# A change to a kernel

A Trainium2 kernel in raw Bass. Each change is traced through the code before it is run; then its result is given, and at the end why.

## The inputs

From the reference program:

~~~python
kernel_name = 'mk_recurrent_d2_jaxref_r8_f5b4fe'
~~~

The reference program's inputs, by name, type and shape:

~~~text
L0_attn_hidden_states: float32 [8, 256, 256]
L0_attn_Wq: float32 [3072, 256]
L0_attn_Wk: float32 [3072, 256]
L0_attn_Wv: float32 [2048, 256]
L0_attn_Wo: float32 [256, 2048]
L0_ffn_wq_gate: int32 [704, 256]
L0_ffn_s_gate: float32 [704]
L0_ffn_wq_up: int32 [704, 256]
L0_ffn_s_up: float32 [704]
L0_ffn_wq_down: int32 [256, 704]
L0_ffn_s_down: float32 [256]
L1_attn_w_qkv: float32 [768, 256]
L1_attn_q_norm_w: float32 [16]
L1_attn_k_norm_w: float32 [16]
L1_attn_w_proj: float32 [256, 256]
L1_attn_b_proj: float32 [256]
L1_ffn_router_w: float32 [8, 256]
L1_ffn_gate_w: float32 [8, 256, 176]
L1_ffn_up_w: float32 [8, 256, 176]
L1_ffn_down_w: float32 [8, 176, 256]
L1_ffn_s_gate_w: float32 [256, 352]
L1_ffn_s_gate_b: float32 [352]
L1_ffn_s_up_w: float32 [256, 352]
L1_ffn_s_up_b: float32 [352]
L1_ffn_s_down_w: float32 [352, 256]
L1_ffn_s_down_b: float32 [256]
~~~

## The kernel

This version passes the check below. Parts that the changes do not touch are left out, as marked.

~~~python
from contextlib import ExitStack
import math
import concourse.bass as bass
from concourse import mybir
F32 = mybir.dt.float32
F32R = mybir.dt.float32r
I32 = mybir.dt.int32
ALU = mybir.AluOpType
ACT = mybir.ActivationFunctionType
AX = mybir.AxisListType
P = 128
D = 256
KC = D // P
NTOK, SEQ, BATCH = 2048, 256, 8
# ... lines 15 to 23 left out
HT = 6
HREST = HID - (HT - 1) * P
H1, D1 = 16, 16
E, I1 = 8, 176
# ... lines 28 to 36 left out
TB = SEQ // P
# ... lines 38 to 41 left out
LINE, OFF = 16, 4
# ... lines 43 to 45 left out
NST = NG * NSTEP
# ... lines 47 to 54 left out
class Names:
    def __init__(self, nc, ctx, prefix):
        self.nc, self.ctx, self.prefix = nc, ctx, prefix
    def sb(self, name, shape, dt=F32, shift=0):
        size = math.prod(shape[1:])
        whole = self.ctx.enter_context(self.nc.sbuf_tensor(self.prefix + name, [shape[0], -(-(size + shift) // LINE) * LINE], dt))
        flat = whole[:, shift:shift + size]
        if len(shape) == 2:
            return flat
        names = "abcdef"[:len(shape) - 1]
        return flat.rearrange(f"p ({' '.join(names)}) -> p {' '.join(names)}", **dict(zip(names[1:], shape[2:])))
    def ps(self, name, shape=(P, 512)):
        return self.ctx.enter_context(self.nc.psum_tensor(self.prefix + name, list(shape), F32))
    def sem(self, name):
        return self.ctx.enter_context(self.nc.semaphore(self.prefix + name))
class Shared:
    def __init__(self, nc, ctx):
# ... lines 72 to 78 stand in the diff
        self.wh, self.wl = n.sb("wh", [P, W_END], F32R), n.sb("wl", [P, W_END], F32R)
class Shared0:
    def __init__(self, nc, ctx):
        n = Names(nc, ctx, "s0_")
        self.tab = n.sb("tab", [P, 4, SEQ])
        self.xs = n.sb("xs", [P, 2, 2, KC, STEP], F32R)
class Shared1:
    def __init__(self, nc, ctx, sh):
        n = Names(nc, ctx, "s1_")
        self.w = sh.wh[:, 0:6 * D * KC].rearrange("p (q c n) -> p q c n", q=2, c=KC)
        self.pt = sh.wh[:, 6 * D * KC:W_END].rearrange("p (r q n) -> p r q n", r=2, q=2)
        self.wp = sh.wl[:, 0:2 * VB * D].rearrange("p (q a d) -> p q a d", q=2, a=VB)
        self.wgu = sh.wl[:, 2 * VG * D:W_END].rearrange("p (r q n) -> p r q n", r=3, q=2)
        self.xt = n.sb("x", [P, TB, D])
        self.stats, self.mv = n.sb("stats", [P, TB, 6]), n.sb("mv", [P, TB, 2])
# ... lines 94 to 114 left out
def stage_first(nc, a, sh, s0, xn_dram, g_dram, wgu_dram, wd_dram, w1_dram, wp_dram):
# ... lines 116 to 119 left out
    PIECES = [("g", i) for i in range(2)] + [("m", i) for i in range(MT)] + [("w", i) for i in range(KC)] + [("p", 0)]
    PIECES = [("g", 0), ("g", 1)] + [x for i in range(8) for x in (("m", i), ("g", i + 2))] + [("m", i) for i in range(8, MT)] \
# ... lines 122 to 128 left out
    with ExitStack() as ctx:
        n = Names(nc, ctx, "f_")
        x, ident, xs = sh.x1, sh.ident, s0.xs
# ... lines 132 to 136 left out
        scale = n.sb("scale", [P, HT, 2])
        sd = n.sb("sd", [P, D])
        act_g = n.sb("act_g", [P, 2, STEP])
        ones, table = n.sb("ones", [P, STEP], F32R), n.sb("table", [P, 1])
        hid = n.sb("hid", [P, NHID, 2, STEP], F32R, shift=OFF)
# ... lines 142 to 148 stand in the diff
        Y = [n.ps(f"down{i}") for i in range(2)]
        S = {s: n.sem(s) for s in ("ones_set", "table_set", "id_in", "own", "consts", "ve_ready", "rs_ready", "xn_ready", "turned", "xs_hi", "xs_lo",
                                   "scale_in", "sd_in", "padded", "w_hi", "w_lo", "d_hi", "d_lo", "nqk_raw", "up_full", "act_ready",
                                   "prod", "hid_hi", "hid_lo", "down_done", "y_ready", "y_act", "y_out",
# ... lines 153 to 170 left out
        with nc.Block() as block:
            @block.sync
            def _(sp):
# ... lines 174 to 205 left out
                sp.dma_start(scale[:, 0:HT - 1, :], scale_in).then_inc(S["scale_in"], 16)
                sp.dma_start(scale[0:HREST, HT - 1, :], scale_rest_in).then_inc(S["scale_in"], 16)
# ... lines 208 to 210 left out
                sp.dma_start(sd[:, :], sd_in.rearrange("(o n) -> o n", o=1).broadcast_to([P, D])).then_inc(S["sd_in"], 16)
                for to, name in ((nw, "norm_w"), (sh.bp, "b_proj"), (sh.db, "down_b"), (sh.rank, "rank")):
                    sp.dma_start(to[:, :], a[name].broadcast_to([P, to.shape[1]])).then_inc(S["const_in"], 16)
                sp.dma_start(rr[:, :, :], a["router"].rearrange("(c p) e -> p c e", p=P)).then_inc(S["const_in"], 16)
                sp.dma_start(sh.bias[:, :, :], a["shared_bias"].rearrange("t p i -> p t i")).then_inc(S["const_in"], 16)
# ... lines 216 to 242 left out
            def _(pool):
# ... lines 244 to 251 left out
                for K in range(L):
                    si, k = divmod(K, HT)
                    if k == 0 and si + 1 < NSTEP:
                        pow_x(si + 1)
                    for i in PIECE_AT.get(K, []):
                        raw_, hi, lo = piece(i)
                        pool.wait_ge(S["piece_hi"], i + 1)
# ... lines 259 to 265 stand in the diff
            @block.scalar
            def _(act):
                def weights_hi(k):
                    for i in range(2):
                        if k == 0:
                            act.wait_ge(w_in[i], 16)
                        act.activation(part(i, w[i][:, 0, :], k), part(i, raw[i][:, :], k), ACT.Copy, bias=-128.0).then_inc(S["w_hi"], 1)
                def down_hi(k):
                    if k == 0:
                        act.wait_ge(w_in[2], 32)
                    act.activation(part(2, w[2][:, 0, :], k), part(2, raw[2][:, :], k), ACT.Copy, bias=-128.0).then_inc(S["d_hi"], 1)
                def xs_hi(si):
# ... lines 278 to 281 left out
                    for c in range(KC):
                        act.wait_ge(S["turned"], KC * si + c + 1)
                        act.activation(xs[:, slot, 0, c, :], T[c][:, :], ACT.Copy).then_inc(S["xs_hi"], 1)
# ... lines 285 to 296 left out
                for K in range(L):
# ... lines 298 to 301 left out
                    act.activation(act_g[:, K % 2, :], G[K % 2][:, :], ACT.Silu, scale=scale[:, k, 0:1]).then_inc(S["act_ready"], 1)
# ... lines 303 to 313 left out
                    act.activation(hid[:, K % NHID, 0, :], act_g[:, K % 2, :], ACT.Copy).then_inc(S["hid_hi"], 1)
                    for i in PIECE_AT.get(K, []):
# ... lines 316 to 319 left out
                        act.activation(hi, raw_, ACT.Copy).then_inc(S["piece_hi"], 1)
                    if K == 4:
                        act.wait_ge(S["const_in"], 96)
                        act.activation(sh.rw[:, 0, :, :], rr[:, :, :], ACT.Copy).then_inc(S["rw_hi"], 1)
                y_silu(NSTEP - 1)
            @block.vector
            def _(dve):
# ... lines 327 to 355 left out
                def xs_lo(si):
                    slot = STEPS[si] % 2
                    for c in range(KC):
                        dve.wait_ge(S["xs_hi"], KC * si + c + 1)
                        dve.tensor_tensor(xs[:, slot, 1, c, :], T[c][:, :], xs[:, slot, 0, c, :], ALU.subtract).then_inc(S["xs_lo"], 1)
# ... lines 361 to 370 left out
                def y_sum(si):
# ... lines 372 to 376 left out
                    for i in range(2):
                        dve.tensor_tensor(y[:, si % 2, i, :].rearrange("p (t d) -> p t d", t=2), Y[i][:, :].rearrange("p (t d) -> p t d", t=2),
                                          sd[:, :].unsqueeze(1).broadcast_to([P, 2, D]), ALU.mult).then_inc(S["y_ready"], 1)
# ... lines 380 to 382 left out
                dve.memset(scale[HREST:, HT - 1, :], 0.0).then_inc(S["padded"], 1)
# ... lines 384 to 390 left out
                for K in range(L):
# ... lines 392 to 413 left out
                    if K == 5:
                        dve.wait_ge(S["rw_hi"], 1)
                        dve.tensor_tensor(sh.rw[:, 1, :, :], rr[:, :, :], sh.rw[:, 0, :, :], ALU.subtract).then_inc(S["const_done"], 1)
                        dve.tensor_scalar(sh.half_bias[:, :], sh.bias[:, :, 0], 0.5, None, ALU.mult).then_inc(S["const_done"], 1)
# ... lines 418 to 473 left out
def stage_attention0(nc, a, sh, s0, l1, xn_dram, g_dram, w1_dram, wp_dram, wgu_dram):
    UN = 2 * HG
    N = NST * UN
# ... lines 477 to 486 left out
        before = [(FIRST[u], own)] if 0 <= own < NST else []
        after = []
# ... lines 489 to 522 left out
    with ExitStack() as ctx:
# ... lines 524 to 544 left out
        S = {s: n_.sem(s) for s in (
            "w_hi", "w_lo", "job_full", "job_free", "job_hi", "rot_add", "rot_hi", "rot_lo", "score_full",
            "max_ready", "exp_ready", "sum_inv", "norm_ready", "turn_full", "turn_hi", "turn_free", "pv_done", "out_hi",
            "out_free", "zeroed", "own", "half_ready", "gated", "merged")}
# ... lines 549 to 559 left out
        with nc.Block() as block:
# ... lines 561 to 643 left out
            def _(pool):
# ... lines 645 to 649 left out
                def rotate_lo(d, q, i):
                    r = rot[q]
                    pool.wait_ge(S["rot_hi"], 2 * d + i + 1)
                    pool.tensor_tensor(r[:, 0:2, :].bitcast(F32R), r[:, 0:2, :], r[:, 2:4, :],
                                       ALU.subtract).then_inc(S["rot_lo"], 1)
# ... lines 655 to 674 left out
                for st, u in SLOTS:
# ... lines 676 to 682 left out
                    if (st, u) in CHUNK_AT:
# ... lines 684 to 686 left out
                        pool.tensor_tensor(wl[:, at], raw[:, i % NRAW, :], wh[:, at], ALU.subtract).then_inc(S["w_lo"], 1)
# ... lines 688 to 693 left out
            def _(act):
                def job_hi(job):
                    name, _ = job
                    if name[0] in "qkv":
                        act.wait_ge(S["job_full"], JOB[job] + 1)
                        act.activation(target(job)[0], PJ[JOB[job] % NJ][:, :], ACT.Copy,
                                       scale=SCALE0 if name[0] == "q" else 1.0).then_inc(S["job_hi"], 1)
                def rot_hi(d, q, i):
                    act.wait_ge(S["rot_add"], 4 * d + 2 * i + 2)
                    act.activation(rot[q][:, 2:4, :].bitcast(F32R), rot[q][:, 0:2, :], ACT.Copy).then_inc(S["rot_hi"], 1)
# ... lines 704 to 711 left out
                def turn_hi(n):
# ... lines 713 to 715 left out
                    act.activation(pt[:, n % 2, 0, :], PT[:, :], ACT.Copy).then_inc(S["turn_hi"], 1)
                def out_hi(n):
                    act.wait_ge(S["pv_done"], n + 1)
                    act.activation(ot[:, 0, n // 2 % HG, :], PO[:, :], ACT.Copy).then_inc(S["out_hi"], 1)
# ... lines 720 to 742 left out
            def _(dve):
                dve.memset(sk[DR:P, 1, :, :].bitcast(F32), 0.0).then_inc(S["zeroed"], 1)
                def job_out(job):
                    name, d = job
                    bank, i = PJ[JOB[job] % NJ], int(name[-1])
                    if name[0] == "r":
                        q = name[1]
                        half = int(name[2])
# ... lines 751 to 770 left out
                    else:
# ... lines 772 to 776 left out
                        else:
                            dve.tensor_tensor(lo, bank[:, :], hi, ALU.subtract).then_inc(S["job_free"], 1)
# ... lines 779 to 783 left out
                def stats_x(m):
# ... lines 785 to 787 left out
                    stats_rows(dve, own, l1, sacc[:, m * TB:(m + 1) * TB, :]).then_inc(l1.ve_ready, 1)
                def norm_x(m):
                    dve.wait_ge(l1.rs_ready, m + 1)
                    root_rows(dve, own, l1)
                    norm_rows(dve, l1, sacc[:, m * TB:(m + 1) * TB, :]).then_inc(l1.xn_ready, 1)
                def rotate(d, q, i):
                    r = rot[q]
                    dve.wait_ge(S["job_free"], JOB[(f"r{q}1", d)] + 1)
                    dve.tensor_tensor(r[:, 0, :], r[:, 0, :], r[:, 2, :], ALU.subtract).then_inc(S["rot_add"], 1)
                    dve.tensor_tensor(r[:, 1, :], r[:, 1, :], r[:, 3, :], ALU.add).then_inc(S["rot_add"], 1)
                def rotate_lo(d, q, i):
                    r = rot[q]
                    dve.wait_ge(S["rot_hi"], 2 * d + i + 1)
                    dve.tensor_tensor(r[:, 0:2, :].bitcast(F32R), r[:, 0:2, :], r[:, 2:4, :],
                                       ALU.subtract).then_inc(S["rot_lo"], 1)
                for st, u in SLOTS:
# ... lines 804 to 813 left out
                    if 0 <= n - 2 < N and n % 2 == 1:
                        h = (n - 2) // 2
                        dve.wait_ge(S["out_hi"], h + 1)
                        dve.tensor_tensor(ot[:, 1, h % HG, :], PO[:, :], ot[:, 0, h % HG, :], ALU.subtract).then_inc(S["out_free"], 1)
# ... lines 818 to 822 left out
                    if 0 <= n < N:
                        dve.wait_ge(S["turn_hi"], n + 1)
                        dve.tensor_tensor(pt[:, n % 2, 1, :], PT[:, :], pt[:, n % 2, 0, :], ALU.subtract).then_inc(S["turn_free"], 1)
# ... lines 826 to 840 left out
            def _(pe):
# ... lines 842 to 872 left out
                def scores(n):
# ... lines 874 to 876 left out
                    if n == 0:
                        pe.wait_ge(S["zeroed"], 1)
# ... lines 879 to 913 left out
                for st, u in SLOTS:
# ... lines 915 to 922 left out
                    if n == N - 1:
                        pe.wait_ge(S["exp_ready"], N - 1)
# ... lines 925 to 929 left out
                    if n == N + 1:
                        rest(PS[(N - 2) % 2], 5)
                    for job in second:
                        do_job(job)
                    if 0 <= n - 1 < N:
                        values(n - 1)
                rest(PS[(N - 2) % 2], 9)
def stage_layer1(nc, sh, l1, wgu_dram, wd_dram, ct_dram, qs_dram, ks_dram, out):
    N = BATCH * H1
    L = MT * NSTEP
    NJ, NPS, NSTK, NGU, ND, NCB, NHID = 3, 1, 4, 3, 3, 3, 3
    PER_LOAD = 2
    SLOTS = range(-H1, N + 5)
    T, Q, V, S_, P_, LOG, CMB, GU, DH = 4, 12, 12, 4, 6, 20, 4, 12, 6
# ... lines 944 to 950 stand in the diff
        if b + 1 < BATCH and u in (0, 1, 5):
            jobs.append((("Q0", "Q1", None, None, None, "V")[u], b + 1))
        if u == 3 and b + 2 < BATCH:
# ... lines 954 to 956 left out
        if b + 1 < BATCH and u in X_AT(b + 1):
            jobs.append((f"X{X_AT(b + 1).index(u)}", b + 1))
# ... lines 959 to 964 left out
    PIECES = [x for K in range(L + 2) for x in (("g", K), ("G", K), ("D0", K - 2), ("u", K), ("U", K), ("D1", K - 2))
              if x[1] >= 0 and not (K >= L and x[1] == K)]
    ITEMS, left, credit = {}, list(PIECES), 0.0
    for n in SLOTS:
        ITEMS[n] = attn_jobs(n)
        if n >= -12:
            credit += (SLOT_GOAL - UNIT if n >= 0 else EARLY_GOAL) - sum(cost(j) for j in ITEMS[n])
            if left and left[0][0] in "GU":
                credit -= cost(left[0])
                ITEMS[n] = [left.pop(0)] + ITEMS[n]
# ... lines 975 to 981 stand in the diff
        behind = [i for i, x in enumerate(items) if i > first and x[0][0] not in "Dgu"]
        last = behind[2] if len(behind) > 2 else len(items)
        items[first:last] = [("l", s)] + items[first + 1:last] + [("L", s)]
# ... lines 985 to 991 stand in the diff
    MERGE_AT = {max(n + 2, 2 * H1 * (s + 1) + 6) + 2 * i: (s, i) for n, s in SUM_AT.items() for i in range(4)}
    def halves(n):
        k = (len(ITEMS[n]) + 1) // 2
        return ITEMS[n][:k], ITEMS[n][k:]
# ... lines 996 to 1008 left out
    CB_COUNT, at = [], [0] * NCB
# ... lines 1010 to 1012 left out
    with ExitStack() as ctx:
# ... lines 1014 to 1017 left out
        qk, sqr = n_.sb("qk", [P, 2, TB, D]), n_.sb("sqr", [P, 2, TB, D])
        ss, rq, tq, three_halves = (n_.sb(s, [P, 4 * H1]) for s in ("ss", "rq", "tq", "three_halves"))
        tqk = n_.sb("tqk", [P, 2, 2, 2, SEQ], F32R)
        zq, sk = n_.sb("zq", [P, 2, NSTK, SEQ], F32R), n_.sb("sk", [P, NSTK, SEQ], F32R, shift=OFF)
# ... lines 1022 to 1032 left out
        lg, eq, oh, oh2 = (n_.sb(s, [P, TT, E]) for s in ("lg", "eq", "oh", "oh2"))
        m1 = n_.sb("m1", [P, TT])
        ct = n_.sb("ct", [E, STEP])
# ... lines 1036 to 1042 left out
        gu_in = l1.gu_in
        zq_in, sk_in = ([n_.sem(f"{s}_in{i}") for i in range(NSTK // PER_LOAD)] for s in ("zq", "sk"))
        tqk_out = [n_.sem(f"tqk_out{i}") for i in range(2)]
        d_in, cb_in = ([n_.sem(f"{s}_in{i}") for i in range(3)] for s in ("d", "cb"))
# ... lines 1047 to 1053 stand in the diff
        def wait_free(engine, item):
            i = JOB[item]
            engine.wait_ge(job_free[i % NJ], i // NJ + 1)
        def wait_full(engine, item):
# ... lines 1058 to 1060 left out
        def stack_of(i):
            return i % (NSTK // PER_LOAD)
        def bank_of(item):
            return PJ[JOB[item] % NJ] if item in JOB else None
        def free_of(item):
            return job_free[JOB[item] % NJ]
        def tokens(m, t):
            at = (m % 2) * SEQ + t * P
# ... lines 1069 to 1071 left out
        with nc.Block() as block:
            @block.sync
            def _(sp):
# ... lines 1075 to 1096 left out
                def store_stack(m, half):
                    wait_free(sp, (f"X{half}", m))
                    for low in range(2):
                        sp.dma_start(qs_dram[m % 2, half, :, :, low].rearrange("h d p n -> (h d) p n"), tqk[:, half, 0, low, :].bitcast(F32))                           .then_inc(tqk_out[half], 16)
                        sp.dma_start(ks_dram[m % 2, half, :, low].rearrange("h d p n -> (d p) h n"), tqk[:, half, 1, low, :].bitcast(F32))                           .then_inc(tqk_out[half], 16)
                def load_stack(i):
# ... lines 1103 to 1107 left out
                    if pair >= NSTK:
                        sp.wait_ge(S["score_full"], 2 * (pair + PER_LOAD - NSTK))
                    half, j = divmod(p, 4)
                    for h in range(2):
                        own = qs_dram[m % 2, half, h, :, :, j:j + PER_LOAD].rearrange("d c p n -> (d c) (p n)")
                        for base in (64 * h, 64 * h + 32):
                            sp.dma_start(zq[base:base + 32, h, at, :].bitcast(F32).rearrange("k p n -> k (p n)"), own)                               .then_inc(zq_in[stack_of(i)], 16)
                    own = ks_dram[m % 2, half, :, :, :, j:j + PER_LOAD].rearrange("h c d p n -> (h c d) (p n)")
                    sp.dma_start(sk[:, at, :].bitcast(F32).rearrange("r p n -> r (p n)"),
                                  own.unsqueeze(1).broadcast_to([4 * D1, 2, PER_LOAD * SEQ])).then_inc(sk_in[stack_of(i)], 16)
# ... lines 1118 to 1155 left out
            def _(pool):
# ... lines 1157 to 1159 left out
                def root_rms(m, i):
                    if i == 0:
                        pool.wait_ge(S["ms_ready"], 2 * m + 2)
                    k = m * 12 + 4 * i
                    pool.tensor_tensor(tq[:, :], rq[:, :], rq[:, :], ALU.mult).then_inc(S["newton"], 1)
                    pool.wait_ge(S["newton"], k + 1)
                    pool.tensor_tensor(tq[:, :], tq[:, :], ss[:, :], ALU.mult).then_inc(S["newton"], 1)
                    pool.wait_ge(S["newton"], k + 2)
                    pool.tensor_tensor(tq[:, :], three_halves[:, :], tq[:, :], ALU.subtract).then_inc(S["newton"], 1)
                    pool.wait_ge(S["newton"], k + 3)
# ... lines 1170 to 1179 stand in the diff
                        pool.wait_ge(S["v_hi"], m + 1)
                    if m == 0 and a == 0:
                        pool.wait_ge(S["vp_zeroed"], 1)
# ... lines 1183 to 1188 left out
                def normalise(n):
                    pool.wait_ge(S["sum_inv"], n + 1)
                    e = pr[:, n % 3]
                    pool.tensor_tensor(e, e, ri[:, n % 3, :].unsqueeze(2).broadcast_to([P, 2, SEQ]), ALU.mult)\
                        .then_inc(S["norm_ready"], 1)
                def out_lo(k):
                    pool.wait_ge(S["out_hi"], k + 1)
                    pool.tensor_tensor(ot[:, 1, k % VB, :], os[:, k % VB, :], ot[:, 0, k % VB, :], ALU.subtract).then_inc(S["out_lo"], 1)
# ... lines 1197 to 1201 left out
                def hid_lo(K):
                    pool.wait_ge(S["hid_hi"], K + 1)
                    pool.tensor_tensor(hid[:, K % NHID, 1, :], ga[:, K % 2, :], hid[:, K % NHID, 0, :], ALU.subtract).then_inc(S["hid_lo"], 1)
# ... lines 1205 to 1212 left out
                    pool.wait_ge(S["gated"], 2 * s + i + 1)
                    pool.tensor_tensor(x1[:, at, :], x1[:, at, :], yy, ALU.add).then_inc(S["merged"], 1)
                pool.memset(three_halves[:, :], 1.5).then_inc(S["consts"], 1)
# ... lines 1216 to 1229 stand in the diff
                        spread(b, 3)
                    if u == 15 and 0 <= b + 1 and b + 3 < BATCH:
                        pow_x(b + 3)
# ... lines 1233 to 1235 left out
                    if 0 <= n + 1 < N:
# ... lines 1237 to 1247 left out
            def _(act):
                def job_out(item):
                    name, m = item
                    bank = bank_of(item)
                    if name == "T":
                        wait_full(act, item)
                        act.activation(xs[:, m // 2 % 2, 0, :, (m % 2) * SEQ:(m % 2 + 1) * SEQ],
                                       bank[:, :].rearrange("p (c n) -> p c n", c=KC), ACT.Copy).then_inc(S["xs_hi"], 1)
                    elif name == "V":
# ... lines 1257 to 1259 left out
                        act.activation(vc[:, 0].rearrange("p t h d -> p (t h d)"), bank[:, :], ACT.Copy).then_inc(S["v_hi"], 1)
                    elif name[0] == "Q":
                        wait_full(act, item)
                        if m >= 1:
                            act.wait_ge(S["ms_ready"], 2 * m)
                        act.activation(sqr[:, :, int(name[1]), :], bank[:, :].rearrange("p (r n) -> p r n", r=2), ACT.Square).then_inc(S["sq_ready"], 1)
                        if m >= 1 and name == "Q0":
                            wait_full(act, ("X1", m - 1))
                        act.activation(qk[:, :, int(name[1]), :], bank[:, :].rearrange("p (r n) -> p r n", r=2), ACT.Copy)\
                           .then_inc(free_of(item), 1)
                    elif name[0] == "X":
                        half = int(name[1])
# ... lines 1272 to 1278 stand in the diff
                            act.wait_ge(ct_stored[(m - 1) % 2], 16 * ((m - 1) // 2 + 1))
                        act.activation(ct[:, :], bank[0:E, :], ACT.Copy, scale=0.5).then_inc(free_of(item), 1)
                    elif name == "G":
# ... lines 1282 to 1287 left out
                        if is_shared(m):
# ... lines 1289 to 1291 left out
                            act.activation(gz[:, :], bank[:, :], ACT.Identity, bias=sh.half_bias[:, k:k + 1], scale=0.5)
                            act.activation(gt[:, m % 2, :], bank[:, :], ACT.Tanh, bias=sh.half_bias[:, k:k + 1], scale=0.5)\
                               .then_inc(free_of(item), 1)
                        else:
                            act.activation(gt[:, m % 2, :], bank[:, :], ACT.Tanh, scale=0.5).then_inc(S["tanh_ready"], 1)
# ... lines 1297 to 1304 left out
                def turn_hi(n):
# ... lines 1306 to 1308 left out
                    act.activation(pt[:, n % 2, 0, :], PT[:, :], ACT.Copy).then_inc(S["turn_hi"], 1)
                def out_low(g):
                    here, there = VHALF * (g % 2), VHALF * (1 - g % 2)
                    act.wait_ge(S["pv_done"], 4 * g + 4)
                    act.activation(ol[here:here + VHALF, :], PO[there:there + VHALF, 0:SEQ], ACT.Copy).then_inc(S["out_low"], 1)
                def out_hi(k):
# ... lines 1315 to 1317 left out
                    act.activation(ot[:, 0, k % VB, :], os[:, k % VB, :], ACT.Copy).then_inc(S["out_hi"], 1)
                def hid_hi(K):
# ... lines 1320 to 1325 left out
                    act.activation(hid[:, K % NHID, 0, :], ga[:, K % 2, :], ACT.Copy).then_inc(S["hid_hi"], 1)
                def y_tanh(s):
                    for i in range(2):
                        act.wait_ge(S["y_ready"], 2 * s + i + 1)
                        act.activation(yt[:, i, :], y[:, i, :], ACT.Tanh, scale=0.5).then_inc(S["y_tanh"], 1)
# ... lines 1331 to 1355 left out
            def _(dve):
# ... lines 1357 to 1361 left out
                def stats_x(m):
                    dve.wait_ge(l1.rs_ready, m)
                    stats_rows(dve, own, l1, x1[:, m * TB:(m + 1) * TB, :]).then_inc(l1.ve_ready, 1)
                def norm_x(m):
# ... lines 1366 to 1368 left out
                    norm_rows(dve, l1, x1[:, m * TB:(m + 1) * TB, :]).then_inc(l1.xn_ready, 1)
                def job_out(item):
                    name, m = item
                    bank = bank_of(item)
                    if name == "T":
                        at = slice((m % 2) * SEQ, (m % 2 + 1) * SEQ)
                        dve.wait_ge(S["xs_hi"], m + 1)
                        dve.tensor_tensor(xs[:, m // 2 % 2, 1, :, at], bank[:, :].rearrange("p (c n) -> p c n", c=KC),
                                          xs[:, m // 2 % 2, 0, :, at], ALU.subtract).then_inc(free_of(item), 1)
                    elif name == "V":
                        dve.wait_ge(S["v_hi"], m + 1)
                        dve.tensor_tensor(vc[:, 1].rearrange("p t h d -> p (t h d)"), bank[:, :],
                                          vc[:, 0].rearrange("p t h d -> p (t h d)"), ALU.subtract).then_inc(free_of(item), 1)
# ... lines 1382 to 1389 stand in the diff
                        wait_full(dve, item)
                        if s >= 2:
                            wait_merged(dve, s - 2)
                        dve.scalar_tensor_tensor(out=s1[:, s % 2, 2 * (m % 2) + t, :], in0=bank[:, 0:D], scalar=0.5, in1=sh.bp[:, :],
                                                 op0=ALU.mult, op1=ALU.add).then_inc(free_of(item), 1)
                    elif name == "L":
                        logits = bank[:, 0:TT * 2 * E].rearrange("p (t q e) -> p t q e", q=2, e=E)
# ... lines 1397 to 1399 left out
                        own(dve.tensor_reduce(m1[:, :], lg[:, :, :], AX.X, ALU.max))
                        dve.tensor_tensor(lg[:, :, :], lg[:, :, :], rows(m1[:, :]), ALU.subtract).then_inc(free_of(item), 1)
                    elif name == "G":
# ... lines 1403 to 1408 left out
                        else:
# ... lines 1410 to 1412 left out
                            dve.scalar_tensor_tensor(out=ga[:, m % 2, :], in0=gt[:, m % 2, :], scalar=1.0, in1=bank[:, :],
                                                     op0=ALU.add, op1=ALU.mult).then_inc(free_of(item), 1)
                    elif name == "U":
                        wait_full(dve, item)
                        if is_shared(m):
                            dve.wait_ge(S["gate_done"], shared_before(m) + 1)
                            dve.scalar_tensor_tensor(out=ga[:, m % 2, :], in0=bank[:, :], scalar=sh.bias[:, m % MT, 1:2],
                                                     in1=ga[:, m % 2, :], op0=ALU.add, op1=ALU.mult).then_inc(free_of(item), 1)
                        else:
                            wait_free(dve, ("G", m))
                            dve.tensor_tensor(ga[:, m % 2, :], ga[:, m % 2, :], bank[:, :], ALU.mult).then_inc(free_of(item), 1)
                def sum_squares(m, r):
                    q = (4, 8)[r]
                    at = slice(2 * H1 * r, 2 * H1 * (r + 1))
                    if r == 0:
                        dve.wait_ge(S["sq_ready"], (m + 1) * TB)
                        if m >= 1:
                            dve.wait_ge(S["newton"], 12 * m)
                    own(dve.tensor_reduce(by_head(ss, r, q), sqr[:, r].rearrange("p t (g d q) -> p (t g) q d", d=D1, q=q), AX.X, ALU.add))
                    own(dve.tensor_scalar(ss[:, at], ss[:, at], 0.5 / D1, RMS_EPS / 2, ALU.mult, ALU.add))
                    dve.tensor_scalar(rq[:, at].bitcast(I32), ss[:, at].bitcast(I32), -0.5, ROOT_BITS, ALU.mult, ALU.add)\
                       .then_inc(S["ms_ready"], 1)
                def scale_rows(m, r):
                    q = (4, 8)[r]
                    if r == 0:
                        dve.wait_ge(S["newton"], 12 * (m + 1))
                        for name in ("Q0", "Q1"):
                            wait_free(dve, (name, m))
                    own_rows = qk[:, r].rearrange("p t (g d q) -> p (t g) d q", d=D1, q=q)
                    dve.tensor_tensor(own_rows, own_rows, by_head(rq, r, q).unsqueeze(2).broadcast_to([P, 2 * H1 // q, D1, q]), ALU.mult)\
                       .then_inc(S[("q_scaled", "k_scaled")[r]], 1)
# ... lines 1444 to 1477 left out
                def y_sum(s):
                    for i in range(2):
# ... lines 1480 to 1482 left out
                        dve.tensor_tensor(y[:, i, :].rearrange("p (t d) -> p t d", t=2), Y[i][:, :].rearrange("p (t d) -> p t d", t=2),
                                          sh.db[:, :].unsqueeze(1).broadcast_to([P, 2, D]), ALU.add).then_inc(S["y_ready"], 1)
# ... lines 1485 to 1491 left out
                for n in SLOTS:
# ... lines 1493 to 1496 left out
                    if 0 <= n + 1 < N:
                        dve.wait_ge(S["score_full"], n + 2)
                        dve.tensor_reduce(nb[:, (n + 1) % 3, :], PS[(n + 1) % NPS][:, :].rearrange("p (t k) -> p t k", t=2), AX.X,
                                          ALU.max, negate=True).then_inc(S["max_ready"], 1)
                    if 0 <= n - 2 < N:
                        dve.wait_ge(S["turn_hi"], n - 1)
                        dve.tensor_tensor(pt[:, n % 2, 1, :], PT[:, :], pt[:, n % 2, 0, :], ALU.subtract).then_inc(S["turn_free"], 1)
# ... lines 1504 to 1510 left out
                        y_act(NSTEP - 1)
                    if 0 <= b + 1 and b + 3 < BATCH and u == 14:
                        stats_x(b + 3)
# ... lines 1514 to 1527 stand in the diff
                    for item in first:
                        job_out(item)
                    if 0 <= n + 1 < N:
# ... lines 1531 to 1543 left out
            def _(pe):
                def do_item(item):
                    name, m = item
                    if name[0] == "D":
                        half = int(name[1])
# ... lines 1549 to 1551 left out
                        if k == 0 and s >= 1:
                            pe.wait_ge(S["y_ready"], 2 * (s - 1) + half + 1)
# ... lines 1554 to 1566 left out
                    if name == "T":
                        pe.wait_ge(l1.xn_ready, m + 1)
                        for c in range(KC):
                            for t in range(TB):
                                i = pe.transpose(bank[:, c * SEQ + t * P:c * SEQ + (t + 1) * P], xt[:, t, c * P:(c + 1) * P], ident[:, :])
# ... lines 1572 to 1577 left out
                    elif name == "V":
                        for t in range(TB):
                            for c in range(KC):
                                i = product(pe, bank[:, t * D:(t + 1) * D], [xs[:, m // 2 % 2, q, c, tokens(m, t)] for q in range(2)],
# ... lines 1582 to 1588 stand in the diff
                                at = half * P
                                i = pe.transpose(bank[:, part * SEQ + t * P:part * SEQ + (t + 1) * P], qk[:, part, t, at:at + P], ident[:, :])
                    elif name[0] == "P":
                        t = int(name[1])
# ... lines 1593 to 1596 left out
                    elif name in "lL":
                        for j in range(2):
                            wait_free(pe, ("T", 2 * m + j))
                        for t in ((0, 1) if name == "l" else (2, 3)):
                            both = bank[:, t * 2 * E:(t + 1) * 2 * E]
                            for c in range(KC):
                                pe.matmul(both.rearrange("p (q e) -> p q e", q=2), xs[:, m % 2, 0, c, t * P:(t + 1) * P], sh.rw[:, :, c, :],
# ... lines 1604 to 1624 left out
                def scores(n):
# ... lines 1626 to 1629 left out
                    if n == 0:
                        pe.wait_ge(S["zeroed"], 2)
# ... lines 1632 to 1680 left out
def program(nc, a, out):
# ... lines 1682 to 1690 left out
    with ExitStack() as ctx:
        sh = Shared(nc, ctx)
# ... lines 1693 to 1713 left out
    return np.concatenate([w[r] for r in rows], axis=1)
# ... lines 1715 to 1741 left out
def kernel(**inputs):
    import numpy as _np
# ... lines 1744 to 1746 left out
    i = {k: _np.asarray(v) for k, v in inputs.items()}
    scales = _np.stack([i["L0_ffn_s_gate"], i["L0_ffn_s_up"]], axis=1)
    shared = _np.stack([i["L1_ffn_s_gate_b"], i["L1_ffn_s_up_b"]], axis=1)
    data = {
        "x": i["L0_attn_hidden_states"].reshape(NTOK, D),
        "ident": _np.eye(P, dtype=_np.float32),
        "rope": rope_tables(),
        "w0": group_weights(i["L0_attn_Wq"], i["L0_attn_Wk"], i["L0_attn_Wv"], i["L0_attn_Wo"]),
        "wg": i["L0_ffn_wq_gate"].T, "wu": i["L0_ffn_wq_up"].T, "wd": i["L0_ffn_wq_down"].T,
# ... lines 1756 to 1762 stand in the diff
            _np.concatenate([i["L1_ffn_gate_w"].transpose(1, 0, 2).reshape(D, E * I1), i["L1_ffn_s_gate_w"]], axis=1),
            _np.concatenate([i["L1_ffn_up_w"].transpose(1, 0, 2).reshape(D, E * I1), i["L1_ffn_s_up_w"]], axis=1),
            _np.concatenate([i["L1_ffn_down_w"].reshape(E * I1, D), i["L1_ffn_s_down_w"]], axis=0)),
        "shared_bias": _np.pad(shared, ((0, MT * P - MW), (0, 0))).reshape(NSH, P, 2),
        "down_b": i["L1_ffn_s_down_b"][None],
        "rank": (E - _np.arange(E, dtype=_np.float32))[None],
# ... lines 1769 to 1771 left out
    for name, value in data.items():
        arrays["in_" + name] = _np.ascontiguousarray(value)
# ... lines 1774 to 1778 left out
~~~

## The check

Each version is built for the chip and then run in the instruction-level simulator with its race detector on. The run must end, and the outputs must be finite and agree with the reference within bounds. A version can fail by a data race, a semaphore race, a deadlock, NaN or inf, wrong values, a read of memory that it has not written, or a refusal by the build. The simulator fills memory that was never written with NaN and refuses most reads of bytes that still belong to an earlier tile.

## Change 1, to the kernel above

~~~diff
--- before.py
+++ after.py
@@ -72,7 +72,8 @@
         n = Names(nc, ctx, "s_")
         self.x1 = n.sb("x1", [P, NT, D])
         self.ident = n.sb("ident", [P, P])
-        self.nqk, self.bp, self.db = (n.sb(s, [P, D]) for s in ("nqk", "bp", "db"))
+        self.bp, self.db = (n.sb(s, [P, D]) for s in ("bp", "db"))
+        self.nqk = n.sb("nqk", [P, 1])
         self.rw = n.sb("rw", [P, 2, KC, E], F32R)
         self.rank = n.sb("rank", [P, E])
         self.bias, self.half_bias = n.sb("bias", [P, NSH, 2]), n.sb("half_bias", [P, NSH])
@@ -142,7 +143,7 @@
         y = n.sb("y", [P, 2, 2, 2 * D])
         praw = n.sb("praw", [P, NRAW, 3 * D])
         split = n.sb("split", [P, NSPLIT, 2, 3 * D], F32R)
-        nw, rr = n.sb("nw", [P, 2 * D]), n.sb("rr", [P, KC, E])
+        nw, rr = n.sb("nw", [P, 2]), n.sb("rr", [P, KC, E])
         T = [n.ps(f"turn{i}") for i in range(KC)]
         G = [n.ps(f"gate{i}") for i in range(2)]
         U = [n.ps(f"up{i}") for i in range(2)]
@@ -259,7 +260,7 @@
                         pool.tensor_tensor(lo, raw_, hi, ALU.subtract).then_inc(S["piece_lo"], 1)
                     if K == 4:
                         pool.wait_ge(S["const_in"], 96)
-                        pool.tensor_tensor(sh.nqk[:, :], nw[:, 0:D], nw[:, D:2 * D], ALU.mult).then_inc(S["nqk_raw"], 1)
+                        pool.tensor_tensor(sh.nqk[:, :], nw[:, 0:1], nw[:, 1:2], ALU.mult).then_inc(S["nqk_raw"], 1)
                         pool.tensor_scalar(sh.bp[:, :], sh.bp[:, :], 0.5, None, ALU.mult).then_inc(S["const_done"], 1)
                         pool.wait_ge(S["nqk_raw"], 1)
                         pool.tensor_scalar(sh.nqk[:, :], sh.nqk[:, :], SCALE1, None, ALU.mult).then_inc(S["const_done"], 1)
@@ -944,7 +945,7 @@
     COST = {"T": T, "Q0": Q, "Q1": Q, "V": V, "P0": P_, "P1": P_, "L": LOG, "C": CMB, "g": GU // 2, "G": GU // 2, "u": GU // 2, "U": GU // 2, "D0": DH, "D1": DH}
     UNIT, SLOT_GOAL, EARLY_GOAL = 10, 28.1, 18
     def X_AT(m):
-        return (7, 8) if m == 0 else (9, 10)
+        return (8, 9) if m == 0 else (9, 10)
     def attn_jobs(n):
         b, u = divmod(n, H1)
         jobs = []
@@ -975,7 +976,7 @@
             while left and (credit >= cost(left[0]) / 2 or n == SLOTS[-1]):
                 credit -= cost(left[0])
                 ITEMS[n] = ITEMS[n] + [left.pop(0)]
-        ITEMS[n].sort(key=lambda item: item[0][0] == "X")
+        ITEMS[n].sort(key=lambda item: item in (("X0", 0), ("X1", 0)))
     for s in range(NSTEP):
         items = ITEMS[2 * H1 * s - 12]
         first = items.index(("L", s))
@@ -985,7 +986,7 @@
     AT = {item: n for n in SLOTS for item in ITEMS[n]}
     ORDER = [("T", 0)] + [item for n in SLOTS for item in ITEMS[n] if item[0][0] not in "Dgul"]
     JOB = {item: i for i, item in enumerate(ORDER)}
-    LOAD_AT = {2 * PER_LOAD * i - 4 if i > 1 else i - 6: i for i in range(N // (2 * PER_LOAD))}
+    LOAD_AT = {2 * PER_LOAD * i - (4 if i else 5): i for i in range(N // (2 * PER_LOAD))}
     U_AT = {n: [K for K in range(L) if AT["U", K] == n] for n in SLOTS}
     HID_AT = {n: [K for K in range(L) if AT["U", K] + 1 == n] for n in SLOTS}
     SUM_AT = {AT["D1", MT * (s + 1) - 1] + 1: s for s in range(NSTEP)}
@@ -1047,7 +1048,7 @@
         ct_stored = [n_.sem(f"ct_stored{i}") for i in range(2)]
         S = {s: n_.sem(s) for s in (
             "own", "consts", "zeroed", "vp_zeroed", "job_full", "xs_hi", "v_hi", "spread",
-            "sq_ready", "ms_ready", "newton", "q_scaled", "k_scaled", "weighted", "turned_hi",
+            "sq_ready", "ms_ready", "newton", "q_scaled", "k_scaled", "turned_hi",
             "score_full", "max_ready", "exp_ready", "sum_inv", "norm_ready", "turn_full", "turn_hi", "turn_free",
             "pv_done", "out_low", "out_free", "out_hi", "out_lo", "tanh_ready", "gate_done", "cmul", "hid_hi", "hid_lo", "down_done",
             "lg_exp", "cm_ready", "y_ready", "y_tanh", "y_act", "gated", "merged", "last_merged", "stored")}
@@ -1170,10 +1171,6 @@
                     pool.tensor_tensor(rq[:, :], rq[:, :], tq[:, :], ALU.mult).then_inc(S["newton"], 1)
                     if i < 2:
                         pool.wait_ge(S["newton"], k + 4)
-                def weigh(m):
-                    pool.wait_ge(S["q_scaled"], m + 1)
-                    pool.tensor_tensor(qk[:, 0], qk[:, 0], sh.nqk[:, :].unsqueeze(1).broadcast_to([P, TB, D]), ALU.mult)\
-                        .then_inc(S["weighted"], 1)
                 def spread(m, a):
                     if a == 0:
                         wait_free(pool, ("V", m))
@@ -1216,14 +1213,16 @@
                 pool.wait_ge(S["consts"], 1)
                 pool.wait_ge(l1.xn_ready, 2)
                 pool.memset(vp[:, :, :, :].bitcast(F32), 0.0).then_inc(S["vp_zeroed"], 1)
+                pool.wait_ge(S["vp_zeroed"], 1)
+                pool.memset(zq[64:P, 0].bitcast(F32), 0.0).then_inc(S["zeroed"], 1)
+                pool.wait_ge(S["zeroed"], 1)
+                pool.memset(zq[0:64, 1].bitcast(F32), 0.0).then_inc(S["zeroed"], 1)
+                pool.wait_ge(S["zeroed"], 2)
                 for n in SLOTS:
                     b, u = divmod(n, H1)
                     if b + 1 < BATCH:
-                        first_root = 3 if b < 0 else 4
-                        if u in (first_root, first_root + 1, first_root + 2):
-                            root_rms(b + 1, u - first_root)
-                        if u == (5 if b < 0 else 8):
-                            weigh(b + 1)
+                        if u in (4, 5, 6):
+                            root_rms(b + 1, u - 4)
                         if u in (6, 11, 15):
                             spread(b + 1, (u - 6 + 1) // 5)
                     if u == 2 and 0 <= b < BATCH:
@@ -1272,7 +1271,8 @@
                         wait_full(act, item)
                         if m >= 1:
                             act.wait_ge(tqk_out[half], 16 * 4 * m)
-                        act.activation(tqk[:, half, :, 0, :], bank[:, :].rearrange("p (r n) -> p r n", r=2), ACT.Copy).then_inc(S["turned_hi"], 1)
+                        act.activation(tqk[:, half, 0, 0, :], bank[:, 0:SEQ], ACT.Copy, scale=sh.nqk[:, 0:1])
+                        act.activation(tqk[:, half, 1, 0, :], bank[:, SEQ:2 * SEQ], ACT.Copy).then_inc(S["turned_hi"], 1)
                     elif name == "C":
                         wait_full(act, item)
                         if m >= 1:
@@ -1382,8 +1382,9 @@
                     elif name[0] == "X":
                         half = int(name[1])
                         dve.wait_ge(S["turned_hi"], 2 * m + half + 1)
-                        dve.tensor_tensor(tqk[:, half, :, 1, :], bank[:, :].rearrange("p (r n) -> p r n", r=2),
-                                          tqk[:, half, :, 0, :], ALU.subtract).then_inc(free_of(item), 1)
+                        dve.scalar_tensor_tensor(out=tqk[:, half, 0, 1, :], in0=bank[:, 0:SEQ], scalar=sh.nqk[:, 0:1],
+                                                 in1=tqk[:, half, 0, 0, :], op0=ALU.mult, op1=ALU.subtract)
+                        dve.tensor_tensor(tqk[:, half, 1, 1, :], bank[:, SEQ:2 * SEQ], tqk[:, half, 1, 0, :], ALU.subtract).then_inc(free_of(item), 1)
                     elif name[0] == "P":
                         t = int(name[1])
                         s = m // 2
@@ -1514,14 +1515,12 @@
                     if 0 <= b and b + 2 < BATCH and u == 0:
                         norm_x(b + 2)
                     if b + 1 < BATCH:
-                        if u in (2, 3):
-                            sum_squares(b + 1, u - 2)
-                        if u == 4 and b < 0:
-                            dve.memset(zq[64:P, 0].bitcast(F32), 0.0).then_inc(S["zeroed"], 1)
-                            dve.memset(zq[0:64, 1].bitcast(F32), 0.0).then_inc(S["zeroed"], 1)
-                        first_scale = 4 if b < 0 else 7
-                        if u in (first_scale, first_scale + 1):
-                            scale_rows(b + 1, u - first_scale)
+                        for r in range(2):
+                            if u == (4 if b < 0 else 2 + r):
+                                sum_squares(b + 1, r)
+                        for r in range(2):
+                            if u == (7 if b < 0 else 7 + r):
+                                scale_rows(b + 1, r)
                     s, r = divmod(n + 12, 2 * H1)
                     if r in (1, 2, 3) and 0 <= s < NSTEP:
                         routing(s, r - 1)
@@ -1582,7 +1581,7 @@
                                             [w[:, q, c, 2 * D:3 * D] for q in range(2)], c == 0, c == KC - 1)
                     elif name[0] == "X":
                         half = int(name[1])
-                        pe.wait_ge(S["weighted"], m + 1)
+                        pe.wait_ge(S["q_scaled"], m + 1)
                         pe.wait_ge(S["k_scaled"], m + 1)
                         for part in range(2):
                             for t in range(TB):
@@ -1756,7 +1755,7 @@
         "scale": scales[0:(HT - 1) * P].reshape(HT - 1, P, 2).transpose(1, 0, 2), "scale_rest": scales[(HT - 1) * P:],
         "sd": i["L0_ffn_s_down"],
         "w_qkv": head_columns(i["L1_attn_w_qkv"]).T, "w_proj": proj_rows(i["L1_attn_w_proj"].T),
-        "norm_w": _np.concatenate([_np.tile(_np.repeat(i[f"L1_attn_{s}_norm_w"], 4), 4) for s in "qk"])[None],
+        "norm_w": _np.stack([_np.tile(_np.repeat(i[f"L1_attn_{s}_norm_w"], 4), 2) for s in "qk"], axis=1),
         "b_proj": i["L1_attn_b_proj"][None],
         "router": i["L1_ffn_router_w"].T,
         "moe_w": tile_weights(
~~~

### Trace

1. Hunks in order.
- `sh.nqk` shrinks from [P, D] to [P, 1].
- `nw` shrinks from [P, 2D] to [P, 2].
- The Pool product of the two norm weights runs on one column each.
- `X_AT(0)` goes from (7, 8) to (8, 9).
- The sort puts only ("X0", 0) and ("X1", 0) last in a slot.
- `LOAD_AT` moves loads 0 and 1.
- Semaphore `weighted` goes, and with it `weigh`.
- The `zq` memsets move from DVE to Pool before its loop, and root/sum/scale slots move for b < 0.
- ACT's X job becomes two activations, the query one with `scale=sh.nqk[:, 0:1]`.
- DVE's X job becomes a `scalar_tensor_tensor` and a `tensor_tensor`.
- PE's X waits on `q_scaled`, and the host `norm_w` becomes a [128, 2] stack.

2. Who fills `nw`? `sp.dma_start(to[:, :], a[name].broadcast_to([P, to.shape[1]]))` now asks for [128, 2]. The host array is `repeat` of 16 weights by 4 (64), tiled by 2 (128), stacked on axis 1: [128, 2], so the broadcast changes nothing. The printed loads give `const_in` 4 + 2 DMAs, 96, and Pool waits for 96. Pool then multiplies two [P, 1] columns, increments `nqk_raw`, waits for it, scales by SCALE1 and increments `const_done`. The counts are unchanged.

3. Is the weight right per partition after the transpose? `scale_rows` views query columns as `(g d q)` with q = 4, so column c = 64g + 4d + q. The old row vector repeated 64 values four times, so column c got w[d]. The transpose takes columns half*128 to half*128 + 127 onto partitions, so p = 64g' + 4d + q for either half, and the tile of two 64s gives w[d]. The `qs_dram` store splits partitions as (h d) p, 2 x 16 x 4, which fits. The key half uses q = 8, but the product of both weights goes on the query alone, as `weigh` did on `qk[:, 0]`. The value is the same, scaled after the transpose.

4. Do the two hi/lo parts agree? PE writes part 0 at `bank[:, 0:SEQ]`. ACT writes hi = rounded(scale * bank); DVE writes bank * nqk - hi. Both use the same fp32 scalar, so hi + lo gives the scaled query. Operands: one PSUM input, one SBUF input and an SBUF [P, 1] pointer starting at partition 0, thus one quadrant. ACT takes a [P, 1] scale, as `Silu` does with `scale[:, k, 0:1]`. A Copy with a pointer scale is not seen elsewhere in the printed code; the Trainium skill (activation tables) says scale may be an immediate or a per-partition pointer whichever table is read.

5. Only the second ACT instruction increments `turned_hi`. Could DVE read the query hi early? The Trainium skill (TensorE and PSUM pages) calls ScalarE and VectorE strict FIFO, but dispatch order is not by itself completion order. The gate code has the same form, `gz` without an increment and then `gt` with `free_of`, but that code's reader is in left-out lines. Both instructions are the same kind, of equal size, on one in-order pipe; the second's completion covers the first. The DVE pair likewise ends with `free_of`, which sp waits for before storing. The two writes touch disjoint regions. A small doubt stays for the detector's rule on this.

6. Is `tqk` free when ACT rewrites it? The wait `tqk_out[half]` >= 64m stands before both activations. Each half stores four DMAs of 16 per m, 64. That holds for m = 1 (64) and m = 7 (448).

7. Who orders the read of `sh.nqk` by ACT and DVE in layer 1? It was written in `stage_first`, whose own Block ends before two further stages. `sh.half_bias` is written there too and read by ACT in layer 1. The removed `weigh` itself had no wait for `const_done`, so nothing is lost.

8. `weigh` took the `q_scaled` wait with it. PE now waits `q_scaled` >= m + 1 and `k_scaled` >= m + 1, both incremented by `scale_rows`. The later overwrite of `qk` by ACT's Q0 still waits for X1 of m - 1 to be full, which covers the transposes. No printed line still names `weighted`.

9. First trips, b = -1. Q0, Q1 run in slots u = 0, 1. DVE runs sum_squares r = 0, 1 at u = 4, waiting `sq_ready` 2, and raises `ms_ready` to 2. Pool roots run at u = 4, 5, 6, the first waiting `ms_ready` 2; `newton` reaches 12. DVE scales both at u = 7, waiting `newton` 12. PE's X0 comes at u = 8. Does Pool's slot 6 hang on DVE's slot 7? Root 2 precedes `spread(0, 0)` there, and V's job is at u = 5. The chain goes forward only. For b >= 0: sums at 2, 3, roots at 4 to 6, scales at 7, 8, X at 9, 10; those slots do not change.

10. Does the new sort upset the banks? `ORDER`, `JOB`, `AT` and `halves` all derive from `ITEMS` after the sort, and PE, ACT and DVE walk the same lists. For m >= 1 X0 may now come earlier within slot u = 9, but its last input, `k_scaled`, is raised in DVE's slot 8, ahead of that slot's items. The L rearrangement works at u = 4, where no X sits.

11. `LOAD_AT`: i = 0 gives -5, i = 1 gives 0, i = 2 gives 4, the last (31) 120. Formerly -6, -5, 4, 120. Load i serves heads 4i to 4i + 3. X1 for m = 0 is now in slot -7, so -5 follows it; load 1 at slot 0 serves head 4. Pair 2 is below NSTK, so that load needs no `score_full`. The store slots and the wait on `tqk_out` are left out; by the printed slots the order can hold.

12. `zq` on Pool: the memsets cover partitions 64-127 of h = 0 and 0-63 of h = 1. The DMAs fill `64 * h` to 64h + 63 of h. These are disjoint. Each memset raises `zeroed` by one, and PE waits for 2 at head 0. Pool's waits for 1 and 2 have only these incrementers. Pool's earlier wait on `xn_ready` 2 was there before; nothing DVE needs for the first two norms depends on the memsets.

13. No fault followed from any step. The riskiest new access is the query lo, computed by DVE from a hi whose ACT write carries no increment; it is closed by the second ACT write, which raises `turned_hi` behind it in order. What remains is the unseen store order on sp and the detector's view of uncounted instructions. The forecast is a pass.

Verdict before the run: it passes the check (chance of passing: 82 in 100).

### Result

The version passed the check.

## Why change 1 passed

A near version failed with a data race:

~~~text
RaceCondition: Serialization hazard (Pool instruction with Q7 core 4 writing SBUF partitions 64-79 then Pool instruction with Q7 core 0 writing SBUF partitions 64-79): the earlier instruction is Pool instruction #309 and engine Pool is only synchronized with Pool instructions through #308 when the current instruction issues; two Q7 cores both reading, or both writing, the same 16 SBUF partitions at the same time can corrupt data and hang the Pool engine (seen on trn2 hardware). Make the Pool engine wait for the earlier instruction's completion before it issues the current one.
Earlier instruction:
[cut]
~~~

From that version to this one:

~~~diff
--- before.py
+++ after.py
@@ -1214,6 +1214,9 @@
                 pool.wait_ge(l1.xn_ready, 2)
                 pool.memset(vp[:, :, :, :].bitcast(F32), 0.0).then_inc(S["vp_zeroed"], 1)
+                pool.wait_ge(S["vp_zeroed"], 1)
                 pool.memset(zq[64:P, 0].bitcast(F32), 0.0).then_inc(S["zeroed"], 1)
+                pool.wait_ge(S["zeroed"], 1)
                 pool.memset(zq[0:64, 1].bitcast(F32), 0.0).then_inc(S["zeroed"], 1)
+                pool.wait_ge(S["zeroed"], 2)
                 for n in SLOTS:
                     b, u = divmod(n, H1)
~~~

The easiest place to break was the block moved to Pool, where whole-tile and half-tile memsets now follow each other. `vp[:, :, :, :]` starts at partition 0, so core 4 writes partitions 64-79. `zq[64:P, 0]` starts at 64, so core 0 writes those same partitions.

The deciding rule comes from the message: two Q7 cores both writing the same 16 partitions at once can corrupt data and hang Pool, so the engine must wait for the earlier completion first. The GPSIMD page adds that consecutive Pool instructions are no barrier between cores. That the tiles differ does not matter.

The message says core 4, then core 0, on 64-79. The likely pair is the `vp` memset and `zq[64:P, 0]`; the instructions are cut. The added `pool.wait_ge(S["vp_zeroed"], 1)` orders them.

The reverse change of cores, from `zq[64:P, 0]` back to a start-0 instruction over all partitions, is covered by `pool.wait_ge(S["zeroed"], 1)` and `pool.wait_ge(S["zeroed"], 2)` before the loop. The two `zq` memsets themselves touch disjoint partitions. Removing only one of the three waits: not run.

In the earlier passing kernel these `zq` memsets stood on DVE, so this pair of Pool instructions did not exist.

The trace in hindsight. The forecast was right, but not for the reason that mattered most. Step 12 closed the `zq` memsets on disjoint bytes and semaphore counts and never asked which Q7 core serves partitions 64-79, so the three added waits got no purpose. Step 13 named the query lo as riskiest; the near run points at the memsets instead.



Step 5 rested on a guess that the second ACT completion covers the first, and its `gz` comparison on a left-out reader; the pass shows the checker accepts the pair and says nothing of the chip. Step 7 rested on the left-out stage order, and step 11 on left-out store slots. The pass also settles in the simulator the pointer scale on `ACT.Copy` that step 4 left open.

To carry over. When memsets move to Pool, work out from each operand's start partition which Q7 core serves which 16 partitions, and check that a completion wait or an explicit drain stands between any two Pool instructions that put different cores on the same partitions, both reading or both writing, even for different tiles.
